# A change to a kernel

A Trainium2 kernel in raw Bass. Each change is traced through the code before it is run; then its result is given, and at the end why.

## The inputs

From the reference program:

~~~python
kernel_name = 'mk_adaln_d1_jaxref_r8_85358e'
_drawn_inputs = setup_inputs
def setup_inputs(seed: int=0):
    np.random.seed(seed)
    _w = jnp.asarray
    def _L0_attn_setup():
        import jax, jax.numpy as jnp
        import numpy as np
        B, T, D = (4, 256, 128)
        key = jax.random.key(seed)
        kx, kq, kk, kv = jax.random.split(key, 4)
        scale = 1.0 / np.sqrt(D)
        return {'x': jax.random.normal(kx, (B, T, D), dtype=jnp.float32), 'Wq': jax.random.normal(kq, (D, D), dtype=jnp.float32) * scale, 'Wk': jax.random.normal(kk, (D, D), dtype=jnp.float32) * scale, 'Wv': jax.random.normal(kv, (D, D), dtype=jnp.float32) * scale}
    _L0_attn_in = _L0_attn_setup()
    def _L0_ffn_setup():
        import jax, jax.numpy as jnp
        import numpy as np
        D = 128
        H = 256
        E = 8
        TOP_K = 2
        N_SHARED = 1
        B, S = (2, 128)
        key = jax.random.key(seed)
        ks = jax.random.split(key, 12)
        sc = 0.02
        return {'hidden': jax.random.normal(ks[0], (B, S, D), jnp.float32), 'router_w': jax.random.normal(ks[1], (D, E), jnp.float32) * sc, 'router_b': jnp.zeros((E,), jnp.float32), 'sw1': jax.random.normal(ks[2], (D, H), jnp.float32) * sc, 'sb1': jnp.zeros((H,), jnp.float32), 'sw2': jax.random.normal(ks[3], (H, D), jnp.float32) * sc, 'sb2': jnp.zeros((D,), jnp.float32), 'rw1': jax.random.normal(ks[4], (E, D, H), jnp.float32) * sc, 'rb1': jnp.zeros((E, H), jnp.float32), 'rw2': jax.random.normal(ks[5], (E, H, D), jnp.float32) * sc, 'rb2': jnp.zeros((E, D), jnp.float32)}
    _L0_ffn_in = _L0_ffn_setup()
    _L0_c = _w((lambda *s: np.random.randn(*s).astype(np.float32) * 0.05)(4, 128))
    _L0_wmod = _w((lambda *s: np.random.randn(*s).astype(np.float32) * 0.05)(128, 6 * 128) * 128 ** (-0.5))
    _d = {'L0_attn_x': _L0_attn_in['x'], 'L0_attn_Wq': _L0_attn_in['Wq'], 'L0_attn_Wk': _L0_attn_in['Wk'], 'L0_attn_Wv': _L0_attn_in['Wv'], 'L0_ffn_router_w': _L0_ffn_in['router_w'], 'L0_ffn_router_b': _L0_ffn_in['router_b'], 'L0_ffn_sw1': _L0_ffn_in['sw1'], 'L0_ffn_sb1': _L0_ffn_in['sb1'], 'L0_ffn_sw2': _L0_ffn_in['sw2'], 'L0_ffn_sb2': _L0_ffn_in['sb2'], 'L0_ffn_rw1': _L0_ffn_in['rw1'], 'L0_ffn_rb1': _L0_ffn_in['rb1'], 'L0_ffn_rw2': _L0_ffn_in['rw2'], 'L0_ffn_rb2': _L0_ffn_in['rb2'], 'L0_c': _L0_c, 'L0_wmod': _L0_wmod}
    _x0 = _d['L0_attn_x']
    _d['L0_attn_x'] = jax.random.normal(jax.random.fold_in(jax.random.key(seed), 1), (4, 512, 128), dtype=_x0.dtype)
    del _x0
    return _d
def setup_inputs(seed=0):
    import zlib
    import numpy as np
    out = dict(_drawn_inputs(seed))
    spreads = {'L0_ffn_router_b': (0.0, 0.8),
     'L0_ffn_sb1': (0.0, 0.8),
     'L0_ffn_sb2': (0.0, 0.287),
     'L0_ffn_rb1': (0.0, 0.8),
     'L0_ffn_rb2': (0.0, 0.8)}
    factors = {'L0_ffn_router_w': 8.0,
     'L0_ffn_sw1': 6.067,
     'L0_ffn_sw2': 5.556,
     'L0_ffn_rw1': 8.0,
     'L0_ffn_rw2': 8.0}
    for name, (base, spread) in spreads.items():
        noise = np.random.default_rng([zlib.crc32(name.encode()), seed]).standard_normal(out[name].shape)
        drawn = base * np.exp(spread * noise) if base else spread * noise
        out[name] = jnp.asarray(drawn.astype(out[name].dtype))
    for name, factor in factors.items():
        out[name] = (out[name] * factor).astype(out[name].dtype)
    return out
~~~

## The kernel

This version passes the check below. Parts that the changes do not touch are left out, as marked.

~~~python
import concourse.bass as bass
from concourse import mybir
from contextlib import ExitStack
import math
F32 = mybir.dt.float32
F32R = mybir.dt.float32r
ALU = mybir.AluOpType
ACT = mybir.ActivationFunctionType
AX = mybir.AxisListType
P = 128
EPS = 1e-5
def adaln_attention_moe(nc, x, early, late, router_b, w1, w2, rb2, out):
    B, S, D = x.shape
    T = S // P
    E = rb2.shape[0]
    NE = E + 1
    HC = w1.shape[2] // P
    NK = NE * HC
    assert D == P and S == 512 and w1.shape[1] == NE
    SCALE = float(D) ** -0.5
    HB = 2
# ... lines 22 to 28 stand in the diff
    VALUES_AT = {(1, 0): 0, (3, 0): 1, (HB * 2, HT - 1): 2, (U - 2, 0): 3}
    ROUTE_ATTENTION = (6, 6, 6)
    ROUTE_PASSAGE = (2, 4)
    WEIGHTS_LO = ((), (), (0,), (1,), (2,), (3, 4), (5, 6), ())
    NORM2_LAST = 20
    H2_LO_LATE = ((B - 2, 19), (B - 1, 35))
# ... lines 35 to 41 stand in the diff
        def sem(name):
            return ctx.enter_context(nc.semaphore(name))
        def full(t):
            return t.bitcast(F32)
        early_sb = sb("early_sb", [P, early.shape[1]])
        late_sb = sb("late_sb", [P, late.shape[1]])
        c_t = early_sb[:, 0:B]
        wmod = early_sb[:, B:B + 6 * D].rearrange("p (m n) -> p m n", m=6)
        o = 0
# ... lines 51 to 57 stand in the diff
        rb2_sb = sb("rb2_sb", [KW, D])
        rb2_hi = sb("rb2_hi", [KW, D], F32R)
        rb2_st = sb("rb2_st", [KW, D], F32R)
        ident = sb("ident", [P, P])
        order = sb("order", [P, E])
        half = sb("half", [P, T])
        euler = sb("euler", [P, T, E])
        w_sb = sb("w_sb", [P, 2 * NE * HC * P])
        w1_sb = w_sb[:, 0:NE * HC * P].rearrange("p (e n) -> p e n", e=NE)
        w2_sb = w_sb[:, NE * HC * P:].rearrange("p (e n) -> p e n", e=NE)
        w1_hi = sb("w1_hi", [P, NE, HC * P], F32R)
# ... lines 69 to 99 left out
        ht = sb("ht", [P, 3, S])
        ht_hi = sb("ht_hi", [P, 2, S], F32R)
        ht_lo = sb("ht_lo", [P, 2, S], F32R)
        q_f = sb("q_f", [P, PLAIN, S])
        q_hi = sb("q_hi", [P, 2, S], F32R)
        q_lo = sb("q_lo", [P, 2, S], F32R)
        nmax = sb("nmax", [P, B, T])
        rsum = sb("rsum", [P, B, T])
        rinv = sb("rinv", [P, B, T])
        n_mid = sb("n_mid", [P, T, D])
        p_sb = sb("p_sb", [P, T, S])
        pt_sb = sb("pt_sb", [P, HB, T, HT * P])
        n2_sb = sb("n2_sb", [P, T, D])
        lg = sb("lg", [P, B, T, E])
        le = sb("le", [P, B, T, E])
        ex = sb("ex", [P, B, T, E])
        es = sb("es", [P, T])[:]
# ... lines 117 to 128 stand in the diff
        SL = 4
        act_sb = p_sb
        t_sb = pt_sb[:].rearrange("p a k q -> p (a k q)").rearrange("p (a s) -> p a s", a=SL)
        t_hi = sb("t_hi", [P, SL, S], F32R)
        t_lo = sb("t_lo", [P, SL, S], F32R)
        out_sb = x_sb[:, 0:2]
        y_sb = x_sb[:, 2:4].rearrange("p b t d -> p b (t d)")
        bank = [ctx.enter_context(nc.psum_tensor(f"bank{i}", [P, 512], F32)) for i in range(8)]
        s_ps, t_ps = bank[0:2], bank[2:4]
        a_ps, q_ps, c_ps, o_ps = bank[4:8]
        x_ps = (c_ps, o_ps)
        hid_ps = bank[0:AHEAD]
        acc_ps = bank[6:8]
        y_last_ps = (a_ps, q_ps)
        def in_q_bank(n, width, count):
# ... lines 144 to 149 stand in the diff
        chosen = (chosen_first, in_q_bank(3, E, T))
        wt = in_q_bank(4, E, T)
        er = in_q_bank(5, T, 1)[:, 0]
        lmax = in_q_bank(6, T, B)
        early_in = sem("early_in")
        x_in = [sem(f"x_in{b}") for b in range(B)]
        late_in = sem("late_in")
        small_in = sem("small_in")
        w1_in = sem("w1_in")
        w2_in = sem("w2_in")
        stored = [sem(f"stored{i}") for i in range(2)]
        stored_last = sem("stored_last")
        consts_ready = sem("consts_ready")
# ... lines 163 to 205 left out
        var_eps2_ready = sem("var_eps2_ready")
        rstd2_ready = sem("rstd2_ready")
        n2_ready = sem("n2_ready")
        n2_transposed = sem("n2_transposed")
        h2_ready = sem("h2_ready")
        h2_hi_ready = sem("h2_hi_ready")
        h2_lo_ready = sem("h2_lo_ready")
        router_mm = sem("router_mm")
        logits_ready = sem("logits_ready")
        route_steps_done = sem("route_steps_done")
        router_exp_ready = sem("router_exp_ready")
# ... lines 217 to 225 stand in the diff
        wb_in = {e: sem(f"wb_in{e}") for e in range(1, NE)}
        weighed_ready = sem("weighed_ready")
        t_hi_ready = sem("t_hi_ready")
        t_lo_ready = sem("t_lo_ready")
        accumulated = sem("accumulated")
        y_ready = sem("y_ready")
        y_transposed = sem("y_transposed")
        out_ready = sem("out_ready")
        SEQ = [(b, k) for b in range(B - 1) for k in range(NK)]
        SEQ += [(B - 1, k) for k in range(HC, NK)] + [(B - 1, k) for k in range(HC)]
        block = ctx.enter_context(nc.Block())
        HALVES = (slice(0, HT * P), slice(HT * P, S))
        def q_pieces(b):
            return tuple(zip((q_ps[:, HALVES[0]], c_ps[:, HALVES[1]]), HALVES)) if b == 0 else ((q_ps[:], slice(0, S)),)
# ... lines 240 to 242 left out
            return b + 1 + (n if b == 0 else 1)
        def weighed(K):
            return sum(k >= HC for b, k in SEQ[:K + 1])
        @block.sync
        def _(sp):
            def load_x(b):
                sp.dma_start(x_sb[:, b], x[b].rearrange("(p t) d -> p t d", t=T)).then_inc(x_in[b], 16)
            load_x(0)
            sp.dma_start(early_sb[:], early).then_inc(early_in, 16)
            sp.dma_start(late_sb[:], late).then_inc(late_in, 16)
            for b in range(1, B):
# ... lines 254 to 266 stand in the diff
                for e in range(1, NE):
                    if b:
# ... lines 269 to 275 stand in the diff
            def store_half(h):
                ts = slice(h * HT, (h + 1) * HT)
                sp.wait_ge(out_ready, B + h)
                sp.dma_start(out[B - 1].rearrange("(p t) d -> p t d", t=T)[:, ts], out_sb[:, (B - 1) % 2, ts]).then_inc(stored_last, 16)
            for b in range(B):
                spread_weights(b)
                if b:
                    store(b - 1)
            for h in range(HB):
                store_half(h)
            for i in range(2):
                sp.wait_ge(stored[i], 16 * ((B - i) // 2))
            sp.wait_ge(stored_last, 16 * HB)
# ... lines 289 to 294 stand in the diff
                i = pool.memset(order[:, e:e + 1], float(E - e))
# ... lines 296 to 302 stand in the diff
                pool.wait_ge(ves, b + 1)
                pool.tensor_tensor(rstd[:, n, b], ve[:, n, b], half[:], ALU.pow).then_inc(rss, 1)
                pool.wait_ge(rss, b + 1)
            def norm1(b):
                rsqrt_var(0, b, var_eps1_ready, rstd1_ready)
                if b < 2:
                    return
                normalise(0, b, x_sb, (), 0, n_sb[:, b], n_ready)
            def normalise(n, b, src, readers, read, dst, done):
                pool.tensor_tensor(n_mid[:], src[:, b], mv[:, n, b, :, 0:1].to_broadcast([P, T, D]), ALU.subtract).then_inc(centred, 1)
                pool.wait_ge(centred, b - 1 if n == 0 else b + B - 1)
                for reader in readers:
                    pool.wait_ge(reader, read)
                pool.tensor_tensor(dst, n_mid[:], rstd[:, n, b, :, None].to_broadcast([P, T, D]), ALU.mult).then_inc(done, 1)
# ... lines 317 to 322 left out
            def h2_split_lo(b):
                pool.wait_ge(h2_hi_ready, b + 1)
                pool.tensor_tensor(h2_lo[:, b], h2[:, b % 2], full(h2_hi[:, b]), ALU.subtract).then_inc(h2_lo_ready, 1)
            def weights_lo(e):
                pool.wait_ge(w_hi_ready, e + 1)
                pool.tensor_tensor(w1_lo[:, e], w1_sb[:, e], full(w1_hi[:, e]), ALU.subtract)
                pool.tensor_tensor(w2_lo[:, e], w2_sb[:, e], full(w2_hi[:, e]), ALU.subtract).then_inc(w_lo_ready, 1)
# ... lines 330 to 333 left out
            pool.tensor_tensor(wv_ga[:], wv[:, None].to_broadcast([P, B, D]), ga[:, :, None].to_broadcast([P, B, D]),
                               ALU.mult).then_inc(wv_ga_ready, 1)
            for u in range(U):
# ... lines 337 to 339 left out
                if u in (U - 4, U - 2):
                    norm2((u - U + 4) // HB)
                if u == U - 3:
# ... lines 343 to 353 left out
        def _(act):
            act.wait_ge(early_in, 16)
            act.activation(silu_e[:], c_t, ACT.Exp, scale=-1.0).then_inc(silu_exp_ready, 1)
            def ht_make(b):
                if b == 0:
                    act.wait_ge(cols1_ready, 1)
                    act.wait_ge(n0_half_transposed, 1)
                    act.activation(ht[:, 0, HALVES[0]], a_ps[:, HALVES[0]], ACT.Identity, scale=ca1[:, 0:1],
# ... lines 362 to 365 left out
                else:
# ... lines 367 to 370 left out
                    act.activation(ht[:, b % 3], a_ps[:], ACT.Identity, scale=ca1[:, b:b + 1], bias=cols[:, SA, b:b + 1]).then_inc(ht_ready, 1)
                if b >= PLAIN:
# ... lines 373 to 377 left out
                    act.activation(ht_hi[:, b % 2], ht[:, b % 3], ACT.Copy).then_inc(ht_hi_ready, 1)
            def q_split_hi(b):
# ... lines 380 to 383 left out
                for n, (ps, cs) in enumerate(q_pieces(b)):
                    act.wait_ge(q_ready, q_count(b, n))
                    act.activation(q_f[:, b, cs] if b < PLAIN else q_hi[:, b % 2, cs], ps, ACT.Copy).then_inc(q_hi_ready, 1)
# ... lines 387 to 393 left out
            def pt_evict(n):
# ... lines 395 to 398 left out
                act.activation(pt_sb[:, u % 2, :, i * P:(i + 1) * P], t_ps[n % 2][:].rearrange("p (k q) -> p k q", k=T),
                               ACT.Copy).then_inc(pt_ready, 1)
            def h2_make(b):
# ... lines 402 to 404 left out
                    act.wait_ge(h2_lo_ready, b - 1)
                    act.wait_ge(router_mm, b - 1)
                act.activation(h2[:, b % 2], a_ps[:], ACT.Identity, scale=cb1[:, b:b + 1], bias=cols[:, SB, b:b + 1]).then_inc(h2_ready, 1)
                act.wait_ge(h2_ready, b + 1)
                act.activation(h2_hi[:, b], h2[:, b % 2], ACT.Copy).then_inc(h2_hi_ready, 1)
            def weights_hi(e):
                if e == 0:
                    act.wait_ge(w1_in, 16)
                    act.wait_ge(w2_in, 16)
                act.activation(w1_hi[:, e], w1_sb[:, e], ACT.Copy)
                act.activation(w2_hi[:, e], w2_sb[:, e], ACT.Copy).then_inc(w_hi_ready, 1)
# ... lines 416 to 426 stand in the diff
                b, first = u // HB, u % HB == 0
                for i in range(HT):
                    if i == 0 and first and 0 < b < B - 1:
                        ht_make(b + 1)
                    if u:
                        pt_evict(HT * (u - 1) + i)
                    if i == 0 and not first and b + 1 < B:
                        q_split_hi(b + 1)
                    if i == 0 and u == U - 2:
                        router_exp(0)
                    if u == 0 and i == 1:
                        ht_make(1)
                    if u < U:
# ... lines 440 to 447 stand in the diff
                    act.wait_ge(wv_ga_transposed, 1)
                    act.activation(wvt_ga[:], o_ps[:].rearrange("p (b d) -> p b d", b=B), ACT.Copy).then_inc(wvt_ga_ready, 1)
                if 2 <= u < U - 1:
                    for e in range(NE * (u - 2) // (U - 3), NE * (u - 1) // (U - 3)):
                        weights_hi(e)
            def gelus(K):
                b, k = SEQ[K]
                act.wait_ge(hidden_ready, K + 1)
                if K >= SL:
                    if SEQ[K - SL][1] < HC:
                        act.wait_ge(t_hi_ready, K - SL + 1)
# ... lines 459 to 462 left out
            def split_hi(K):
# ... lines 464 to 468 left out
                if K >= SL:
                    act.wait_ge(accumulated, K - SL + 1)
                    act.wait_ge(t_lo_ready, K - SL + 1)
                src = act_sb if k < HC else t_sb
                act.activation(t_hi[:, K % SL], src[:, K % SL], ACT.Copy).then_inc(t_hi_ready, 1)
            def y_evac(b, cs=slice(0, S)):
                act.wait_ge(accumulated, (b + 1) * NK)
# ... lines 476 to 478 left out
                               bias=gbb2[:, b:b + 1]).then_inc(y_ready, 1)
            for K in range(HC):
                gelus(K)
                split_hi(K)
            gelus(HC)
            for K in range(HC, B * NK):
                b, k = divmod(K, NK)
                if K + 1 < B * NK:
                    gelus(K + 1)
                for late, when in H2_LATE:
# ... lines 489 to 496 stand in the diff
                y_evac(B - 1, slice(h * HT * P, (h + 1) * HT * P))
        @block.vector
        def _(dve):
            def layer_stats(n, b, src, sts, t0, t1):
                for t in range(t0, t1):
                    i = dve.bn_stats(stats[:, n, b, t], src[:, b, t])
                i.then_inc(sts, 1)
            def layer_mean_var(n, b, sts, mvs, ves):
                dve.wait_ge(sts, (b + 1) * (1 if n == 0 else HB))
                for t in range(T):
# ... lines 507 to 509 left out
                dve.tensor_scalar(ve[:, n, b], mv[:, n, b, :, 1], EPS, None, ALU.add).then_inc(ves, 1)
# ... lines 511 to 514 left out
            def norm1(b, t0, t1):
                dve.wait_ge(rstd1_ready, b + 1)
                for t in range(t0, t1):
                    i = dve.tensor_scalar(n_sb[:, b, t], x_sb[:, b, t], mv[:, 0, b, t, 0:1], rstd[:, 0, b, t:t + 1],
                                          ALU.subtract, ALU.mult)
# ... lines 520 to 523 left out
            def ht_split_lo(b):
# ... lines 525 to 527 left out
                dve.tensor_tensor(ht_lo[:, b % 2], ht[:, b % 3], full(ht_hi[:, b % 2]), ALU.subtract).then_inc(ht_lo_ready, 1)
            def q_split_lo(b):
# ... lines 530 to 532 left out
                dve.tensor_tensor(q_lo[:, b % 2], q_ps[:], full(q_hi[:, b % 2]), ALU.subtract).then_inc(q_lo_ready, 1)
            def value_evict(b):
                dve.wait_ge(values_mm, b + 1)
                dve.tensor_copy(v_sb[:, b].rearrange("p t d -> p (t d)"), a_ps[:]).then_inc(values_ready, 1)
# ... lines 537 to 543 left out
            def residual(u):
# ... lines 545 to 547 left out
                for t in range(t0, t0 + HT):
                    i = dve.scalar_tensor_tensor(x1_sb[:, b, t], x_ps[u % 2][:, (t - t0) * D:(t - t0 + 1) * D], rinv[:, b, t:t + 1],
                                                 x_sb[:, b, t], ALU.mult, ALU.add)
# ... lines 551 to 557 left out
            def norm2(b, t):
                if t == 0:
                    dve.wait_ge(rstd2_ready, b + 1)
                    dve.wait_ge(n2_transposed, b)
                i = dve.tensor_scalar(n2_sb[:, t], x1_sb[:, b, t], mv[:, 1, b, t, 0:1], rstd[:, 1, b, t:t + 1], ALU.subtract, ALU.mult)
                if t == T - 1:
                    i.then_inc(n2_ready, 1)
            def h2_split_lo(b):
                dve.wait_ge(h2_hi_ready, b + 1)
                dve.tensor_tensor(h2_lo[:, b], h2[:, b % 2], full(h2_hi[:, b]), ALU.subtract).then_inc(h2_lo_ready, 1)
            def router_logits(b):
# ... lines 569 to 576 stand in the diff
                dve.tensor_tensor(le[:, b], lg[:, b], lmax[:, b, :, None].to_broadcast([P, T, E]), ALU.subtract).then_inc(logits_less_max_ready, 1)
            def router_steps(b):
                count = [ROUTE_STEPS * b]
                def step(make, *args):
                    if count[0]:
                        dve.wait_ge(route_steps_done, count[0])
                    make(*args).then_inc(route_steps_done, 1)
                    count[0] += 1
                def by_token(a):
                    return a[:, :, None].to_broadcast([P, T, E])
                dve.wait_ge(router_exp_ready, b + 1)
                step(dve.tensor_reduce, es, ex[:, b], AX.X, ALU.add)
                yield
                step(dve.reciprocal, er, es)
                yield
                step(dve.tensor_tensor, pr, ex[:, b], by_token(er), ALU.mult)
                yield
                for n, left in enumerate((pr, pr_left)):
                    step(dve.tensor_reduce, top, left, AX.X, ALU.max)
                    yield
                    step(dve.tensor_tensor, is_top, left, by_token(top), ALU.is_ge)
                    yield
                    step(dve.tensor_tensor, is_top, is_top, order[:, None].to_broadcast([P, T, E]), ALU.mult)
                    yield
                    step(dve.tensor_reduce, first_of, is_top, AX.X, ALU.max)
                    yield
                    step(dve.tensor_tensor, chosen[n], is_top, by_token(first_of), ALU.is_equal)
                    yield
                    if n == 0:
                        step(dve.scalar_tensor_tensor, pr_left, chosen[0], -2.0, pr, ALU.mult, ALU.add)
                        yield
                step(dve.tensor_tensor, chosen[0], chosen[0], chosen[1], ALU.add)
                yield
# ... lines 610 to 628 stand in the diff
            dve.wait_ge(silu_steps, 1)
            dve.reciprocal(silu_r[:], silu_d[:]).then_inc(silu_steps, 1)
            dve.wait_ge(silu_steps, 2)
            dve.tensor_tensor(silu_s[:], silu_r[:], c_t, ALU.mult).then_inc(silu_steps, 1)
            norm1(0, 0, HT)
            dve.wait_ge(modulation_mm, 1)
            dve.tensor_copy(cols[:, SA:GA + 1], t_ps[0][:, 0:3 * B].rearrange("p (m b) -> p m b", m=3)).then_inc(cols_ready, 1)
            dve.wait_ge(cols_ready, 1)
            dve.tensor_scalar(ca1[:], cols[:, CA], 1.0, None, ALU.add).then_inc(cols1_ready, 1)
            norm1(0, HT, T)
            dve.wait_ge(g_ready, 1)
            dve.tensor_scalar(g_f[:], q_ps[:, 0:D], SCALE, None, ALU.mult).then_inc(g_split_steps, 1)
            stats1(1)
            def gate_columns(n, m):
                dve.tensor_scalar(g_sign[:, n], cols[:, m], 0.0, 2.0, ALU.is_ge, ALU.mult).then_inc(g_cols_steps, 1)
                dve.wait_ge(g_cols_steps, 4 * n + 1)
                dve.tensor_scalar(g_unit[:, n], g_sign[:, n], -1.0, None, ALU.add).then_inc(g_cols_steps, 1)
# ... lines 646 to 650 left out
            def g_split():
# ... lines 652 to 654 left out
                dve.tensor_tensor(g_lo[:], g_f[:], full(g_hi[:]), ALU.subtract).then_inc(g_split_steps, 1)
            def set_up(u):
# ... lines 657 to 665 left out
                if u == 2:
# ... lines 667 to 669 left out
                    dve.tensor_scalar(cb1[:], cols[:, CB], 1.0, None, ALU.add).then_inc(cols1_ready, 1)
# ... lines 671 to 673 left out
                if u == 3:
# ... lines 675 to 677 left out
                    dve.tensor_copy(rb2_st[0:64], full(rb2_hi[0:64]))
                    dve.tensor_tensor(rb2_st[64:KW], rb2_sb[64:KW], full(rb2_hi[64:KW]), ALU.subtract).then_inc(rb2_steps, 1)
# ... lines 680 to 683 left out
            for u in range(U + 1):
                b, first = u // HB, u % HB == 0
                if u < U:
                    row_max(HT * u)
                    if u == U - 2:
                        route_on(ROUTE_ATTENTION[0])
                    if u == U - 1:
                        route_on(ROUTE_ATTENTION[2])
# ... lines 692 to 713 left out
                if u == U - 2:
                    route_on(ROUTE_ATTENTION[1])
                if u >= 2:
                    residual(u - 2)
                    stats2(u - 2)
                if not first and b + 3 < B:
                    stats1(b + 3)
                if u < U:
                    set_up(u)
                if u == U - 3:
                    router_logits(0)
# ... lines 725 to 731 stand in the diff
                if k < HC:
                    return
                e = k // HC
                dve.wait_ge(gelu_ready, K + 1)
                dve.wait_ge(wb_in[e], 16 * (b + 1))
                if K >= SL:
                    dve.wait_ge(t_hi_ready, K - SL + 1)
                    dve.wait_ge(t_lo_ready, K - SL + 1)
                elif K == HC:
                    dve.wait_ge(context_ready, U)
                dve.tensor_tensor(t_sb[:, K % SL], act_sb[:, K % SL], wb[b % 2][:, e - 1], ALU.mult).then_inc(weighed_ready, 1)
            def split_lo(K):
                k = SEQ[K][1]
                dve.wait_ge(t_hi_ready, K + 1)
                if K >= SL:
                    dve.wait_ge(accumulated, K - SL + 1)
                src = act_sb if k < HC else t_sb
                dve.tensor_tensor(t_lo[:, K % SL], src[:, K % SL], full(t_hi[:, K % SL]), ALU.subtract).then_inc(t_lo_ready, 1)
            def output(b):
# ... lines 751 to 753 left out
                dve.tensor_tensor(out_sb[:, b % 2].rearrange("p t d -> p (t d)"), a_ps[:],
                                  x1_sb[:, b].rearrange("p t d -> p (t d)"), ALU.add).then_inc(out_ready, 1)
            def output_half(h):
# ... lines 757 to 760 left out
                dve.tensor_tensor(out_sb[:, (B - 1) % 2, ts], y_last_ps[h][:, 0:HT * P].rearrange("p (t d) -> p t d", t=HT),
                                  x1_sb[:, B - 1, ts], ALU.add).then_inc(out_ready, 1)
            split_lo(0)
            residual(U - 1)
            split_lo(1)
            stats2(U - 1)
            for K in range(1, B * NK):
                b, k = divmod(K, NK)
                if K + 1 < B * NK:
                    weigh(K + 1)
                if b + 1 < B:
                    if b and k == ROUTE_AT[b]:
                        route = router_steps(b + 1)
                    if b == 0 or k >= ROUTE_AT[b]:
                        next(route, None)
                if K > 1:
                    split_lo(K)
                for late, when in LOGITS_LATE:
                    if K == when + 1:
                        router_logits(late)
# ... lines 781 to 788 stand in the diff
                    if K == when:
                        h2_split_lo(late)
                if b and k == 6:
                    output(b - 1)
            for h in range(HB):
                output_half(h)
        @block.tensor
        def _(pe):
            def product(ps, lhs, rhs, start=True, stop=True):
                pe.matmul(ps, lhs[0], rhs[0], start=start, stop=False)
                pe.matmul(ps, lhs[0], rhs[1], start=False, stop=False)
# ... lines 800 to 806 stand in the diff
                    pe.wait_ge(values_ready, b - 1)
                for t in range(T):
                    if b == 0 and t < T - 1:
                        pe.wait_ge(n0_tile_ready, t + 1)
                    else:
                        pe.wait_ge(n_ready, b + 1)
                    ps = o_ps if b == 0 and t >= HT else a_ps
                    i = pe.transpose(ps[:, t * P:(t + 1) * P], n_sb[:, b, t], ident[:])
                    if b == 0 and t == HT - 1:
                        i.then_inc(n0_half_transposed, 1)
                i.then_inc(n_transposed, 1)
            def q_project(b):
# ... lines 819 to 828 left out
                else:
# ... lines 830 to 836 left out
                    product(q_ps[:], (g_hi[:], g_lo[:]), (ht_hi[:, b % 2], ht_lo[:, b % 2])).then_inc(q_ready, 1)
# ... lines 838 to 852 left out
            def p_transposes(n):
# ... lines 854 to 858 left out
                for k in range(T):
                    i = pe.transpose(t_ps[n % 2][:, k * P:(k + 1) * P], p_sb[:, n % T, k * P:(k + 1) * P], ident[:])
                i.then_inc(p_transposed, 1)
            def values(b):
# ... lines 863 to 866 left out
                if b == B - 1:
                    pe.wait_ge(h2_ready, 1)
                for k in range(T):
                    i = pe.matmul(a_ps[:, k * D:(k + 1) * D], ht[:, b % 3, k * P:(k + 1) * P], wvt_ga[:, b], start=True, stop=True)
# ... lines 871 to 876 left out
                    pe.wait_ge(x1_ready, u - 1)
                elif u == 1:
                    pe.wait_ge(cols_ready, 2)
                for t in range(HT):
                    for k in range(T):
                        i = pe.matmul(x_ps[u % 2][:, t * D:(t + 1) * D], pt_sb[:, u % 2, k, t * P:(t + 1) * P], v_sb[:, b, k],
                                      start=(k == 0), stop=(k == T - 1))
                i.then_inc(context_ready, 1)
            def n2_transposes(b):
                pe.wait_ge(n2_ready, b + 1)
                pe.wait_ge(ht_ready, B)
# ... lines 888 to 895 stand in the diff
                    i = pe.transpose(a_ps[:, t * P:(t + 1) * P], n2_sb[:, t], ident[:])
                i.then_inc(n2_transposed, 1)
            def router(b):
                pe.wait_ge(h2_ready, b + 1)
                if b == 0:
                    pe.wait_ge(q_lo_ready, split_count(B - 1))
# ... lines 902 to 925 stand in the diff
            filler(4, HT * P)
            filler(1, P)
            pe.wait_ge(silu_steps, 3)
            modulation(t_ps[0], (SA, CA, GA))
            pe.wait_ge(late_in, 16)
            pe.matmul(q_ps[:, 0:D], wq, wk, start=True, stop=True).then_inc(g_ready, 1)
            n_transposes(0)
            q_project(0)
            for u in range(U + 1):
                b, first = u // HB, u % HB == 0
                for i in range(HT):
                    if i == 0 and first and 0 < b < B - 1:
                        n_transposes(b + 1)
                    if u < U:
# ... lines 940 to 946 left out
                    if i == 0 and u in (U - 3, U - 1):
                        n2_transposes((u - U + 3) // HB)
                if u == 0:
                    n_transposes(1)
                    pe.wait_ge(wv_ga_ready, 1)
                    for n in range(B):
                        i = pe.transpose(o_ps[:, n * D:(n + 1) * D], wv_ga[:, n], ident[:])
                    i.then_inc(wv_ga_transposed, 1)
                if u == 1:
                    modulation(o_ps, (SB, CB, GB))
                if u >= 2:
                    context(u - 2)
# ... lines 959 to 965 stand in the diff
                e, c = divmod(k, HC)
                if K % NK == 0:
                    pe.wait_ge(h2_hi_ready, b + 1)
                    pe.wait_ge(h2_lo_ready, b + 1)
                if b == 0 and c == 0:
                    pe.wait_ge(w_lo_ready, e + 1)
                if K < 2:
                    pe.wait_ge(probs_ready, T * B - 1 + K)
                elif K < AHEAD:
                    pe.wait_ge(pt_ready, T * B - 3 + K)
# ... lines 976 to 979 left out
            def accumulate(K):
                b, k = SEQ[K]
                e, c = divmod(k, HC)
                if K == 0:
                    pe.wait_ge(x1_ready, U - 1)
                if K == NK:
                    pe.wait_ge(x1_ready, U)
                if K % NK == 0 and b >= 2:
                    pe.wait_ge(y_ready, b - 1)
                pe.wait_ge(t_hi_ready, K + 1)
                pe.wait_ge(t_lo_ready, K + 1)
                cs = slice(c * D, (c + 1) * D)
                i = product(acc_ps[b % 2][:], (w2_hi[:, e, cs], w2_lo[:, e, cs]), (t_hi[:, K % SL], t_lo[:, K % SL]),
# ... lines 993 to 1005 stand in the diff
                    i = pe.transpose(a_ps[:, t * P:(t + 1) * P], y_sb[:, b % 2, t * P:(t + 1) * P], ident[:])
                i.then_inc(y_transposed, 1)
            def y_transposes_half(h):
                pe.wait_ge(y_ready, B + h)
                pe.wait_ge(out_ready, B - 1)
                pe.wait_ge(logits_ready, B)
                for t in range(HT):
                    n = h * HT + t
                    i = pe.transpose(y_last_ps[h][:, t * P:(t + 1) * P], y_sb[:, (B - 1) % 2, n * P:(n + 1) * P], ident[:])
                i.then_inc(y_transposed, 1)
            hidden(0)
            hidden(1)
            context(U - 1)
            hidden(2)
            hidden(3)
            for K in range(B * NK):
                b, k = divmod(K, NK)
# ... lines 1023 to 1030 stand in the diff
                for late, when in LOGITS_LATE:
# ... lines 1032 to 1038 stand in the diff
            for h in range(HB):
                y_transposes_half(h)
def kernel(L0_attn_x, L0_attn_Wq, L0_attn_Wk, L0_attn_Wv, L0_ffn_router_w, L0_ffn_router_b, L0_ffn_sw1, L0_ffn_sb1,
           L0_ffn_sw2, L0_ffn_sb2, L0_ffn_rw1, L0_ffn_rb1, L0_ffn_rw2, L0_ffn_rb2, L0_c, L0_wmod):
    import numpy as np
    import concourse.bacc as bacc
    from concourse.bass_utils import run_bass_kernel_spmd
    f = lambda a: np.asarray(a)
    E, D, H = f(L0_ffn_rw1).shape
    hc = H // P
    w1 = np.concatenate([f(L0_ffn_sw1)[None], f(L0_ffn_rw1)]).transpose(1, 0, 2)
# ... lines 1050 to 1056 stand in the diff
        "w1": w1, "w2": w2.reshape(P, E + 1, hc * D), "rb2": f(L0_ffn_rb2),
    }
    arrays = {k: np.ascontiguousarray(v) for k, v in arrays.items()}
    nc = bacc.Bacc("TRN2", target_bir_lowering=False, num_devices=1)
    args = [nc.dram_tensor(n, a.shape, mybir.dt.from_np(a.dtype), kind="ExternalInput").ap() for n, a in arrays.items()]
    out = nc.dram_tensor("out", arrays["x"].shape, F32, kind="ExternalOutput").ap()
    adaln_attention_moe(nc, *args, out)
    r = run_bass_kernel_spmd(nc, [arrays], core_ids=[0])
    return r.results[0]["out"]
~~~

## The check

Each version is built for the chip and then run in the instruction-level simulator with its race detector on. The run must end, and the outputs must be finite and agree with the reference within bounds. A version can fail by a data race, a semaphore race, a deadlock, NaN or inf, wrong values, a read of memory that it has not written, or a refusal by the build. The simulator fills memory that was never written with NaN and refuses most reads of bytes that still belong to an earlier tile.

## Change 1, to the kernel above

~~~diff
--- before.py
+++ after.py
@@ -22,7 +22,8 @@
     HT = T // HB
     U = B * HB
     KW = 64 + E
-    WHOLE = 96
+    G = 32
+    WHOLE, HI, LO = range(3)
     PLAIN = 2
     H2_LATE = ((B - 2, 0), (B - 1, 26))
     LOGITS_LATE = ((B - 2, 14), (B - 1, 31))
@@ -35,7 +36,7 @@
     AHEAD = 4
     ROUTE_STEPS = 18
     ROUTE_AT = (0, 3, 2)
-    WT_AT = (12, 12, 11)
+    BIAS_AT = 8
     with ExitStack() as ctx:
         def sb(name, shape, dt=F32):
             return ctx.enter_context(nc.sbuf_tensor(name, shape, dt))
@@ -51,7 +52,7 @@
         wq = late_sb[:, o:o + D]; o += D
         wk = late_sb[:, o:o + D]; o += D
         wv = late_sb[:, o:o + D]; o += D
-        router_w = late_sb[:, o:o + E]; o += E
+        router_w = late_sb[:, o:o + G]; o += G
         b1 = late_sb[:, o:o + NK].rearrange("p (e c) -> p e c", c=HC); o += NK
         sb2 = late_sb[:, o:o + 1]
         rb_sb = sb("rb_sb", [P, E])
@@ -117,12 +118,13 @@
         top = sb("top", [P, T])[:]
         first_of = sb("first_of", [P, T])[:]
         chosen_first = sb("chosen_first", [P, T, E])[:]
-        wst = sb("wst", [P, T, WHOLE + E])
+        lgt = sb("lgt", [P, T, G])
+        wst = sb("wst", [P, 3, T, G])
+        wst_t = sb("wst_t", [P, 3, P])
         wt_t = sb("wt_t", [KW, 2, S], F32R)
-        wt_rows = sb("wt_rows", [WHOLE + E, 2, S])
         wb_even = sb("wb_even", [P, E, S])
         wb = (wb_even, w_sb[:, 0:E * S].rearrange("p (e s) -> p e s", e=E))
-        wt_dram = nc.dram_tensor("wt_dram", [B, E, S], F32).ap()
+        wt_dram = nc.dram_tensor("wt_dram", [B, 3, G, S], F32).ap()
         h2 = sb("h2", [P, 2, S])
         h2_hi = sb("h2_hi", [P, B, S], F32R)
         h2_lo = sb("h2_lo", [P, B, S], F32R)
@@ -144,6 +146,7 @@
             o = (B + n) * T * E
             t = q_ps[:, o:o + count * width]
             return t.rearrange("p (n w) -> p n w", n=count)
+        logits_ps = q_ps[:, 0:T * G].rearrange("p (t g) -> p t g", t=T)
         pr = in_q_bank(0, E, T)
         pr_left = in_q_bank(1, E, T)
         is_top = in_q_bank(2, E, T)
@@ -217,9 +220,10 @@
         logit_max_ready = sem("logit_max_ready")
         logits_less_max_ready = sem("logits_less_max_ready")
         wst_ready = sem("wst_ready")
-        wst_transposed = sem("wst_transposed")
-        wt_rows_ready = sem("wt_rows_ready")
-        wt_t_ready = sem("wt_t_ready")
+        logits_turned = sem("logits_turned")
+        wst_turned = sem("wst_turned")
+        wt_split_stored = sem("wt_split_stored")
+        wt_t_in = sem("wt_t_in")
         hidden_ready = sem("hidden_ready")
         gelu_ready = sem("gelu_ready")
         wt_stored = sem("wt_stored")
@@ -254,13 +258,24 @@
                 load_x(b)
             sp.dma_start(w1_sb, w1).then_inc(w1_in, 16)
             sp.dma_start(w2_sb, w2).then_inc(w2_in, 16)
-            sp.wait_ge(consts_ready, 5)
+            sp.wait_ge(consts_ready, 6)
             for q in (0, 32, 64):
                 sp.dma_start(rb2_sb[q:q + E, :], rb2).then_inc(small_in, 16)
             sp.dma_start(rb_sb[:], router_b.to_broadcast([P, E])).then_inc(small_in, 16)
+            def load_split(b):
+                sp.wait_ge(wt_split_stored, 32 * (b + 1))
+                if b >= 2:
+                    sp.wait_ge(accumulated, (b - 1) * NK)
+                for q, kind in ((0, HI), (32, LO), (64, HI)):
+                    sp.dma_start(full(wt_t[q:q + E, b % 2]), wt_dram[b, kind, 0:E]).then_inc(wt_t_in, 16)
             def spread_weights(b):
-                sp.wait_ge(wt_rows_ready, b + 1)
-                sp.dma_start(wt_dram[b], wt_rows[WHOLE:WHOLE + E, b % 2]).then_inc(wt_stored, 16)
+                sp.wait_ge(wst_turned, b + 1)
+                for kind in range(3):
+                    sp.dma_start(wt_dram[b, kind].rearrange("g (t n) -> t g n", t=T),
+                                 wst_t[:, kind]).then_inc(
+                        wt_stored if kind == WHOLE else wt_split_stored, 16)
+                if b:
+                    load_split(b)
                 sp.wait_ge(wt_stored, 16 * (b + 1))
                 if b == 1:
                     sp.wait_ge(w_lo_ready, NE)
@@ -269,7 +284,9 @@
                         sp.wait_ge(wb_in[e], 16 * b)
                     if b >= 2:
                         sp.wait_ge(weighed_ready, (b - 1) * (NK - HC) - (NE - 1 - e) * HC)
-                    sp.dma_start(wb[b % 2][:, e - 1], wt_dram[b, e - 1:e].to_broadcast([P, S])).then_inc(wb_in[e], 16)
+                    sp.dma_start(wb[b % 2][:, e - 1], wt_dram[b, WHOLE, e - 1:e].to_broadcast([P, S])).then_inc(wb_in[e], 16)
+                if b == 0:
+                    load_split(b)
             def store(b):
                 sp.wait_ge(out_ready, b + 1)
                 sp.dma_start(out[b].rearrange("(p t) d -> p t d", t=T), out_sb[:, b % 2]).then_inc(stored[b % 2], 16)
@@ -289,6 +306,7 @@
         @block.gpsimd
         def _(pool):
             pool.memset(wst[:], 0.0).then_inc(filler_ready, 1)
+            pool.memset(full(wt_t[:]), 0.0).then_inc(consts_ready, 1)
             pool.memset(half[:], -0.5).then_inc(consts_ready, 1)
             pool.memset(ident[:], 0.0).then_inc(consts_ready, 1)
             for e in range(E):
@@ -296,7 +314,7 @@
             i.then_inc(consts_ready, 1)
             pool.memset(rb2_sb[:], 0.0).then_inc(consts_ready, 1)
             pool.memset(euler[:], math.e).then_inc(consts_ready, 1)
-            pool.wait_ge(consts_ready, 5)
+            pool.wait_ge(consts_ready, 6)
             pool.affine_select(out=ident[:], in_=ident[:], compare_op=ALU.not_equal, fill=1.0, base=0,
                                pattern=[[-1, P]], channel_multiplier=1).then_inc(consts_ready, 1)
             def rsqrt_var(n, b, ves, rss):
@@ -416,11 +434,6 @@
             def router_exp(b):
                 act.wait_ge(logits_less_max_ready, b + 1)
                 act.activation(ex[:, b], le[:, b], ACT.Exp).then_inc(router_exp_ready, 1)
-            def weight_rows(b):
-                act.wait_ge(wst_transposed, b + 1)
-                if b >= 2:
-                    act.wait_ge(wt_stored, 16 * (b - 1))
-                act.activation(wt_rows[WHOLE:, b % 2], a_ps[WHOLE:WHOLE + E, :], ACT.Copy).then_inc(wt_rows_ready, 1)
             ht_make(0)
             q_split_hi(0)
             for u in range(U + 1):
@@ -440,8 +453,6 @@
                         exps(HT * u + i)
                     if i == 0 and u in (U - 3, U - 1):
                         h2_make((u - U + 3) // HB)
-                if u == U - 1:
-                    weight_rows(0)
                 if u == U:
                     router_exp(1)
                 if u == 0:
@@ -489,8 +500,6 @@
                     if K == when + 2:
                         h2_make(late)
                 split_hi(K)
-                if b + 1 < B and k == WT_AT[b] + 2:
-                    weight_rows(b + 1)
                 if b and k == 2:
                     y_evac(b - 1)
             for h in range(HB):
@@ -569,8 +578,9 @@
                 dve.wait_ge(router_mm, b + 1)
                 if b == 0:
                     dve.wait_ge(small_in, 64)
-                dve.tensor_tensor(lg[:, b], q_ps[:, b * T * E:(b + 1) * T * E].rearrange("p (t e) -> p t e", t=T),
-                                  rb_sb[:, None, :].to_broadcast([P, T, E]), ALU.add).then_inc(logits_ready, 1)
+                dve.transpose(lgt[:].rearrange("p t g -> p (t g)"), q_ps[:, 0:T * G]).then_inc(logits_turned, 1)
+                dve.wait_ge(logits_turned, b + 1)
+                dve.tensor_tensor(lg[:, b], lgt[:, :, 0:E], rb_sb[:, None, :].to_broadcast([P, T, E]), ALU.add).then_inc(logits_ready, 1)
                 dve.wait_ge(logits_ready, b + 1)
                 dve.tensor_reduce(lmax[:, b], lg[:, b], AX.X, ALU.max).then_inc(logit_max_ready, 1)
                 dve.wait_ge(logit_max_ready, b + 1)
@@ -610,19 +620,20 @@
                 step(dve.tensor_tensor, wt, chosen[0], pr, ALU.mult)
                 yield
                 if b:
-                    dve.wait_ge(wst_transposed, b)
-                step(dve.tensor_copy, wst[:, :, 0:E].bitcast(F32R), wt)
+                    dve.wait_ge(wst_turned, b)
+                step(dve.tensor_copy, wst[:, HI, :, 0:E].bitcast(F32R), wt)
                 yield
-                dve.tensor_copy(wst[:, :, 64:64 + E].bitcast(F32R), wt)
-                step(dve.tensor_copy, wst[:, :, WHOLE:WHOLE + E], wt)
+                step(dve.tensor_copy, wst[:, WHOLE, :, 0:E], wt)
                 assert count[0] == ROUTE_STEPS * (b + 1)
-                dve.tensor_tensor(wst[:, :, 32:32 + E].bitcast(F32R), wt, wst[:, :, 0:E], ALU.subtract).then_inc(wst_ready, 1)
+                dve.tensor_tensor(wst[:, LO, :, 0:E].bitcast(F32R), wt, wst[:, HI, :, 0:E], ALU.subtract).then_inc(wst_ready, 1)
                 yield
-            def weights_t(b):
-                dve.wait_ge(wt_rows_ready, b + 1)
-                if b >= 2:
-                    dve.wait_ge(accumulated, (b - 1) * NK)
-                dve.tensor_copy(wt_t[:, b % 2], a_ps[0:KW, :]).then_inc(wt_t_ready, 1)
+                dve.wait_ge(route_steps_done, count[0])
+                dve.wait_ge(wst_ready, b + 1)
+                if b:
+                    dve.wait_ge(wt_stored, 16 * b)
+                    dve.wait_ge(wt_split_stored, 32 * b)
+                dve.transpose(wst_t[:].rearrange("p k n -> p (k n)"), wst[:].rearrange("p k t g -> p (k t g)")).then_inc(wst_turned, 1)
+                yield
             stats1(0)
             dve.wait_ge(silu_exp_ready, 1)
             dve.tensor_scalar(silu_d[:], silu_e[:], 1.0, None, ALU.add).then_inc(silu_steps, 1)
@@ -725,7 +736,6 @@
                 if u == U - 1:
                     router_logits(1)
                     route = router_steps(1)
-            weights_t(0)
             row_sums(U - 1)
             def weigh(K):
                 b, k = SEQ[K]
@@ -781,8 +791,6 @@
                 if b + 1 < B:
                     if b and k >= ROUTE_AT[b]:
                         next(route, None)
-                    if k == WT_AT[b] + 3:
-                        weights_t(b + 1)
                 if NORM2_LAST <= K < NORM2_LAST + T:
                     norm2(B - 1, K - NORM2_LAST)
                 for late, when in H2_LO_LATE:
@@ -800,7 +808,7 @@
                 return pe.matmul(ps, lhs[1], rhs[0], start=False, stop=stop)
             def n_transposes(b):
                 if b == 0:
-                    pe.wait_ge(consts_ready, 6)
+                    pe.wait_ge(consts_ready, 7)
                 else:
                     pe.wait_ge(ht_ready, b)
                 if b >= 2:
@@ -888,8 +896,6 @@
                 pe.wait_ge(values_ready, B - 1 if b == 0 else B)
                 if b:
                     pe.wait_ge(h2_ready, b)
-                if b >= 2:
-                    pe.wait_ge(wt_t_ready, b - 1)
                 if b == B - 1:
                     pe.wait_ge(out_ready, 1)
                 for t in range(T):
@@ -902,24 +908,14 @@
                 else:
                     pe.wait_ge(wst_ready, b)
                 for t in range(T):
-                    i = pe.matmul(q_ps[:, (b * T + t) * E:(b * T + t + 1) * E], h2[:, b % 2, t * P:(t + 1) * P], router_w, start=True, stop=True)
+                    i = pe.matmul(q_ps[t * G:(t + 1) * G, 0:T * G], router_w, h2[:, b % 2, t * P:(t + 1) * P], start=True, stop=True)
                 i.then_inc(router_mm, 1)
-            def w_transposes(b):
-                pe.wait_ge(wst_ready, b + 1)
-                pe.wait_ge(h2_ready, min(b + 2, B))
-                if b:
-                    pe.wait_ge(wt_t_ready, b)
-                if b >= 2:
-                    pe.wait_ge(out_ready, b - 1)
-                for t in range(T):
-                    i = pe.transpose(a_ps[0:WHOLE + E, t * P:(t + 1) * P], wst[:, t], ident[:])
-                i.then_inc(wst_transposed, 1)
             def modulation(ps, parts):
                 for n, m in enumerate(parts):
                     i = pe.matmul(ps[:, n * B:(n + 1) * B], wmod[:, IN_WMOD[m]], silu_s[:], start=True, stop=True)
                 i.then_inc(modulation_mm, 1)
             def filler(n, width):
-                zeros = wst[:].rearrange("p t n -> p (t n)")
+                zeros = wst[:].rearrange("p k t g -> p (k t g)")
                 for _ in range(n):
                     pe.matmul(s_ps[0][:, 0:width], zeros[:, 0:P], zeros[:, 0:width], start=True, stop=True)
             pe.wait_ge(filler_ready, 1)
@@ -959,7 +955,6 @@
                 if u == U - 3:
                     router(0)
                 if u == U - 1:
-                    w_transposes(0)
                     router(1)
             def hidden(K):
                 b, k = SEQ[K]
@@ -993,13 +988,13 @@
                             start=(K % NK == 0), stop=(K % NK == NK - 1))
                 i.then_inc(accumulated, 1)
             def expert_bias(b):
-                pe.wait_ge(wt_t_ready, b + 1)
+                pe.wait_ge(wt_t_in, 48 * (b + 1))
                 if b == 0:
                     pe.wait_ge(rb2_steps, 2)
                 pe.matmul(acc_ps[b % 2][:], rb2_st[:], wt_t[:, b % 2], start=False, stop=False)
             def y_transposes(b):
                 pe.wait_ge(y_ready, b + 1)
-                pe.wait_ge(wt_t_ready, min(b + 2, B))
+                pe.wait_ge(h2_ready, min(b + 3, B))
                 if b:
                     pe.wait_ge(out_ready, b)
                 for t in range(T):
@@ -1023,8 +1018,6 @@
                 n = K + AHEAD
                 if n < B * NK:
                     hidden(n)
-                if b + 1 < B and k == WT_AT[b]:
-                    w_transposes(b + 1)
                 for late, when in H2_LATE:
                     if K == when:
                         n2_transposes(late)
@@ -1032,7 +1025,7 @@
                     if K == when:
                         router(late)
                 accumulate(K)
-                if k == 3:
+                if k == BIAS_AT:
                     expert_bias(b)
                 if b and k == 4:
                     y_transposes(b - 1)
@@ -1050,7 +1043,7 @@
     w2 = np.concatenate([f(L0_ffn_sw2)[None], f(L0_ffn_rw2)]).reshape(E + 1, hc, P, D).transpose(2, 0, 1, 3)
     b1 = np.concatenate([f(L0_ffn_sb1)[None], f(L0_ffn_rb1)]).reshape(E + 1, hc, P).transpose(2, 0, 1)
     early = np.concatenate([f(L0_c).T, f(L0_wmod)], axis=1)
-    late = np.concatenate([f(L0_attn_Wq), f(L0_attn_Wk), f(L0_attn_Wv), f(L0_ffn_router_w),
+    late = np.concatenate([f(L0_attn_Wq), f(L0_attn_Wk), f(L0_attn_Wv), np.pad(f(L0_ffn_router_w), ((0, 0), (0, 32 - E))),
                            b1.reshape(P, -1), f(L0_ffn_sb2)[:, None]], axis=1)
     arrays = {
         "x": f(L0_attn_x), "early": early, "late": late, "router_b": f(L0_ffn_router_b)[None],
~~~

### Trace

**Step 1. The hunks in order.**
- Constants: `G = 32`; `WHOLE, HI, LO` become indices 0 to 2; `WT_AT` goes and `BIAS_AT = 8` arrives.
- `router_w` becomes 32 columns of `late_sb`, padded on the host.
- New SBUF: `lgt`, `wst` [P,3,4,32], `wst_t` [P,3,128]. `wt_rows` goes. `wt_dram` becomes [B,3,32,S].
- `logits_ps` is named and never used in printed lines.
- Semaphores: `logits_turned`, `wst_turned`, `wt_split_stored` and `wt_t_in` replace three.
- SP: `consts_ready` 6, new `load_split`, new stores, broadcasts from kind WHOLE.
- Pool: memset of `wt_t`, one more `consts_ready`.
- ACT: `weight_rows` and its calls go.
- DVE: `router_logits` turns bank `q_ps`; the tail of `router_steps` is rewritten with a transpose and one more `yield`; `weights_t` goes.
- PE: `consts_ready` 7; `w_transposes` and several waits go; the router matmul swaps operands; `expert_bias` waits `wt_t_in` and moves to k = 8; `y_transposes` waits `h2_ready`.

**Step 2. Constants and memsets.** Pool increments come from `wt_t`, `half`, `ident`, `order`, `rb2_sb` and `euler`: six. The affine select, behind the wait at 6, makes seven. SP's 6 covers the `wt_t` memset before any split load, and PE's 7 covers `ident`. The printed lines agree; waits on `consts_ready` in left-out lines cannot be seen.

**Step 3. Does the router matmul land legally, and on the right tokens?** `q_ps[t * G:(t + 1) * G, 0:T * G]` starts at partitions 0, 32, 64, 96. `router_w` is [128,32], the moving tile [128,128], the output [32,128]. The Trainium skill's TensorE page asks that an output occupy partitions 32j to 32j+32, which holds. Row 32t+g, column n holds expert g for token column 128t+n. The 32×32 block transpose gives `lgt[32a+i, c, j]` = expert j of column 128a+32c+i. Tokens are permuted relative to the former layout, but routing is per token. The second transpose gives `wst_t[32a+g, kind, 32c+i]` = weight g of column 128a+32c+i, and the store `"g (t n) -> t g n"` writes it at column 128a+n. The permutation undoes itself.

**Step 4. Does reusing columns 0:128 of `q_ps` for every batch collide?** `in_q_bank(0)` starts at 4·4·8 = 128, so scratch is disjoint. For b ≥ 1 PE waits `pe.wait_ge(wst_ready, b)`, raised by the LO subtract, the last reader of `wt` in that bank for batch b−1. The earlier turn and the `lg` add precede it through `logits_turned` and `logits_ready`. The new wst transpose touches SBUF only.

**Step 5. `wt_t` contents.** Rows 0–7 get HI, 32–39 LO, 64–71 HI, matching `rb2_st` with hi in 0:64 and lo in 64:72. Other rows are zero from the memset. For b ≥ 2, `accumulated ≥ (b-1)*NK` follows `expert_bias(b-2)` at k = 8 in PE order. The DMA writes through `full(...)`, so it does not cast. Whether the builder insists that an F32R matmul operand be written as F32R the Trainium skill does not say; nor does it say whether a [4,32,128] destination may face a [128,128] source. Both stay open as small refusal risks.

**Step 6. How many resumptions does `router_steps` need now?** Count its yields: sum 1, reciprocal 2, `pr` 3; n = 0: top 4, is_top 5, order 6, first_of 7, chosen 8, pr_left 9; n = 1: 10 to 14; chosen add 15; `wt` product 16; HI copy 17; WHOLE and LO together, then the `yield` kept as context: 18. The new `dve.transpose(...).then_inc(wst_turned, 1)` stands after that yield, so it is issued only by the 19th `next`. The count assertion still sees 18 steps and passes.

**Step 7. Who supplies the 19th `next`?** For batch 0: `route_on(ROUTE_ATTENTION[0])` and `[1]` at u = U−2 and `[2]` at u = U−1, with `ROUTE_ATTENTION = (6, 6, 6)`: 18. Then at u = U−1 the line `route = router_steps(1)` replaces the generator. The diff leaves these constants alone. Could `ROUTE_PASSAGE = (2, 4)`, used in left-out lines, serve batch 0? The former schedule answers: `w_transposes(1)` was called at K = 12, and batch 1's loop resumptions at K = 1..12 are 12. Adding 2 + 4 gives exactly 18, the old need, so the passage resumptions fit batch 1. Batch 0's three sixes also matched the old need exactly. Lines 692–713 are left out, so an extra resumption there is not excluded, but nothing printed gives one.

**Step 8. Other batches.** Batch 1 has 17 resumptions in the loop (K = 1..17) plus 6, which is 23. Batch 2 has k = 3..17 twice, 30; batch 3 has k = 2..17 twice, 32. All exceed 19. Only batch 0 is one short.

**Step 9. What follows from the missing transpose.** `wst_turned` is not incremented for batch 0. SP's first act in `spread_weights(0)` is `sp.wait_ge(wst_turned, b + 1)`, that is 1, so none of batch 0's weight stores, broadcasts or split loads is issued. On DVE, K = 1 calls `weigh(2)`: k = 2, e = 1, and `dve.wait_ge(wb_in[e], 16 * (b + 1))` needs 16 from `spread_weights(0)`. DVE stops there. The only later source of `wst_turned` is batch 1's 19th resumption on the same DVE queue, behind that wait, and itself behind `dve.wait_ge(wst_turned, b)` at 1. That closes a cycle between SP and DVE. PE then stalls in `accumulate(2)` on `t_lo_ready`.

**Step 10. Remaining places.** `wt_t_in` is shared by successive loads, with no direct wait between batches 0 and 1. Batch 1's turn at resumption 19 falls at K = 13, near `split_lo(13)`, which waits `accumulated` 10, after PE's bias wait. The order inside that trip is the second thing to doubt: `next` precedes `split_lo(13)`, and trip 12's split waits only `accumulated` 9, before `expert_bias(0)`. A count of 48 met by mixed loads is thus possible, but execution does not reach it. `y_transposes` waits `h2_ready` min(b+3, 4), ordering `a_ps` after `h2_make`'s read; this is sound.

**Step 11. Weighing.** The semaphore doubt in step 10 lies beyond the stall, and the refusal risks in step 5 rest on unknown rules. The missing 19th resumption stops SP and DVE on every schedule, subject only to the unseen lines. The forecast is a hang, met at `weigh(2)`.

Verdict before the run: it deadlocks (chance of passing: 7 in 100).

### Result

The version deadlocked.

~~~text
DeadlockException: Deadlock detected!
simulate(): machine quiescent with 8 timeline(s) still parked — deadlock:
  Core 0: DVE waits for SP, SP waits for DVE.
  Core 0: DVE is stuck at I-1302 (EventSemaphore, just before kernel.py:752): wb_in1 (Sem177) is 0 and must be >= 16. SP I-70 (DMACopy, kernel.py:287) would add 16, but comes 3 instructions after I-66, where SP is stuck; 3 more instructions would add to it.
  Core 0: SP is stuck at I-66 (DMACopy, kernel.py:274): wst_turned (Sem171) is 0 and must be >= 1. DVE I-1423 (StreamTranspose, kernel.py:635) would add 1, but comes 73 instructions after I-1302, where DVE is stuck; 2 more instructions would add to it.
  Core 0: PL is stuck at I-282 (TensorTensor, kernel.py:340): logits_less_max_ready (Sem168) is 2 and must be >= 3. DVE I-1450 (TensorTensor, kernel.py:587) would add 1, but comes 89 instructions after I-1302, where DVE is stuck; 1 more instruction would add to it.
  Core 0: PE is stuck at I-2409 (EventSemaphore, just before kernel.py:806): t_hi_ready (Sem186) is 2 and must be >= 3. ACT I-464 (Activation, kernel.py:484) would add 1, but ACT is stuck at it; 69 more instructions would add to it.
  Core 0: ACT is stuck at I-464 (Activation, kernel.py:484): weighed_ready (Sem185) is 0 and must be >= 1. DVE I-1303 (TensorTensor, kernel.py:752) would add 1, but comes 1 instruction after I-1302, where DVE is stuck; 63 more instructions would add to it.
~~~

## Why change 1 failed

Another version passed the same check. Against the failing version:

~~~diff
--- before.py
+++ after.py
@@ -28,7 +28,7 @@
     H2_LATE = ((B - 2, 0), (B - 1, 26))
     LOGITS_LATE = ((B - 2, 14), (B - 1, 31))
     VALUES_AT = {(1, 0): 0, (3, 0): 1, (HB * 2, HT - 1): 2, (U - 2, 0): 3}
-    ROUTE_ATTENTION = (6, 6, 6)
+    ROUTE_ATTENTION = (6, 6, 7)
     ROUTE_PASSAGE = (2, 4)
     WEIGHTS_LO = ((), (), (0,), (1,), (2,), (3, 4), (5, 6), ())
     NORM2_LAST = 20
@@ -223,7 +223,7 @@
         logits_turned = sem("logits_turned")
         wst_turned = sem("wst_turned")
         wt_split_stored = sem("wt_split_stored")
-        wt_t_in = sem("wt_t_in")
+        wt_t_in = [sem(f"wt_t_in{i}") for i in range(2)]
         hidden_ready = sem("hidden_ready")
         gelu_ready = sem("gelu_ready")
         wt_stored = sem("wt_stored")
@@ -267,7 +267,7 @@
                 if b >= 2:
                     sp.wait_ge(accumulated, (b - 1) * NK)
                 for q, kind in ((0, HI), (32, LO), (64, HI)):
-                    sp.dma_start(full(wt_t[q:q + E, b % 2]), wt_dram[b, kind, 0:E]).then_inc(wt_t_in, 16)
+                    sp.dma_start(full(wt_t[q:q + E, b % 2]), wt_dram[b, kind, 0:E]).then_inc(wt_t_in[b % 2], 16)
             def spread_weights(b):
                 sp.wait_ge(wst_turned, b + 1)
                 for kind in range(3):
@@ -988,7 +988,7 @@
                             start=(K % NK == 0), stop=(K % NK == NK - 1))
                 i.then_inc(accumulated, 1)
             def expert_bias(b):
-                pe.wait_ge(wt_t_in, 48 * (b + 1))
+                pe.wait_ge(wt_t_in[b % 2], 48 * (b // 2 + 1))
                 if b == 0:
                     pe.wait_ge(rb2_steps, 2)
                 pe.matmul(acc_ps[b % 2][:], rb2_st[:], wt_t[:, b % 2], start=False, stop=False)
~~~

Batch 0's weights are never turned. `router_steps` yields 18 times up to and including the LO subtract: 3, then 6 and 5 in the `n` loop, then the chosen add, `wt`, the HI copy and the LO subtract. Change 1 put `dve.transpose(...).then_inc(wst_turned, 1)` after the eighteenth yield, so a nineteenth `next` must issue it. `ROUTE_ATTENTION = (6, 6, 6)` gives 18, and `route = router_steps(1)` then drops the generator.

The message agrees: I-1423 and "2 more instructions" make three increments of `wst_turned` for four batches, the first of them 73 instructions behind I-1302. SP stands at I-66 in `spread_weights(0)`, waiting for 1. DVE stands at I-1302 in `weigh(2)`, waiting for `wb_in1`, which SP's I-70 would raise. Each is ahead of what the other needs; ACT, PE and Pool stall behind them.

The rule comes from the code: a Python generator emits only what its resumptions reach. `(6, 6, 7)` supplies the nineteenth and cures the fault. A chip would hang too, because the missing instruction is absent from the program and the two semaphore waits cannot be met.

The trace in hindsight. Steps 6 to 9 decided it: 18 resumptions, 19 needed.

Step 9 is false in "stalls in `accumulate(2)` on `t_lo_ready`": `t_hi_ready` is waited first, and the message shows it at 2, needing 3. Its "The only later source of `wst_turned`" is too narrow: the message counts three later increments, for batches 1 to 3, all behind DVE's wait.

Step 10 is false in "A count of 48 met by mixed loads is thus possible". Before batch 1's turn at K = 13, `weigh(14)` needs `hidden(14)`, issued by PE at K = 10, after the bias at K = 8. The likely pair is batches 2 and 3: the turn at K = 47 needs only `hidden(48)`, issued at K = 44 before that trip's bias. The passing version's `wt_t_in[b % 2]` removes it; not run alone.

Step 7's passage share rested on left-out lines. Step 5's refusal doubts are settled: both versions built.

To carry over. When a change adds an instruction after a yield in a generator that emits a kernel, recount the yields against the resumptions that each batch's schedule supplies. The shortest schedule can leave the last instruction, and its semaphore increment, out of the program.
